# A change to a kernel

A Trainium2 kernel in Tile. Each change is traced through the code before it is run; then its result is given, and at the end why.

## The inputs

From the reference program:

~~~python
kernel_name = 'mk_sandwich_d1_jaxref_r8_fc04b2'
~~~

The reference program's inputs, by name, type and shape:

~~~text
L0_attn_hidden_states: float32 [4, 512, 256]
L0_attn_in_proj_w: float32 [1024, 256]
L0_attn_conv_w: float32 [512, 4]
L0_attn_conv_b: float32 [512]
L0_attn_x_proj_w: float32 [48, 512]
L0_attn_dt_proj_w: float32 [512, 16]
L0_attn_dt_proj_b: float32 [512]
L0_attn_A: float32 [512, 16]
L0_attn_D: float32 [512]
L0_attn_out_proj_w: float32 [256, 512]
L0_ffn_w_router: float32 [256, 16]
L0_ffn_we1: float32 [16, 256, 128]
L0_ffn_we3: float32 [16, 256, 128]
L0_ffn_we2: float32 [16, 128, 256]
L0_ffn_ws1: float32 [256, 512]
L0_ffn_ws3: float32 [256, 512]
L0_ffn_ws2: float32 [512, 256]
~~~

## The kernel

This version passes the check below. Lines that stand in the diff are not repeated here, as marked.

~~~python
from contextlib import ExitStack
import concourse.bass as bass
import concourse.tile as tile
from concourse import mybir
from concourse.bass import ts
from concourse.masks import make_identity
from concourse._compat import with_exitstack
F32 = mybir.dt.float32
AF = mybir.ActivationFunctionType
# ... lines 10 to 15 stand in the diff
R = 16
KC = 4
# ... lines 18 to 322 stand in the diff
    from concourse.bass_utils import run_bass_kernel_spmd
    v = {k: np.asarray(x) for k, x in inputs.items()}
    m, f = "L0_attn_", "L0_ffn_"
# ... lines 326 to 347 stand in the diff
        k: nc.dram_tensor(f"in_{k}", x.shape, mybir.dt.from_np(x.dtype), kind="ExternalInput").ap()
        for k, x in arrays.items()
    }
    out = nc.dram_tensor("out_x", (B, L, D), F32, kind="ExternalOutput").ap()
    with tile.TileContext(nc) as tc:
        mamba_then_moe(tc, aps, out)
    r = run_bass_kernel_spmd(nc, [{f"in_{k}": x for k, x in arrays.items()}], core_ids=[0])
    return r.results[0]["out_x"]
~~~

## The check

Each version is built for the chip and then run in the instruction-level simulator with its race detector on. The run must end, and the outputs must be finite and agree with the reference within bounds. A version can fail by a data race, a semaphore race, a deadlock, NaN or inf, wrong values, a read of memory that it has not written, or a refusal by the build. The simulator fills memory that was never written with NaN and refuses most reads of bytes that still belong to an earlier tile. Tile gives a tile its slot at its first write; tiles of one tag take their slots in the order in which the code first writes them, while other ready work may be reordered; a deadlock over slots is found when the kernel is built.

## Change 1, to the kernel above

~~~diff
--- before.py
+++ after.py
@@ -10,6 +10,7 @@
 ALU = mybir.AluOpType
 AX = mybir.AxisListType
 P = 128
+HP = P // 2
 B, L, D = 4, 512, 256
 DI = 512
 NS = 16
@@ -18,305 +19,528 @@
 E, H, HS = 16, 128, 512
 TOPK = 4
 EPS = 1e-5
-NI = L // P
-NT = B * NI
 CD = D // P
 CI = DI // P
-CH = HS // P
+U = 256
+NU = U // P
+UB = L // U
+N = B * UB
 SG = 2
 NG = NS // SG
+SB = 4
+CH = HS // H
+EX = CH + E
+EB = 4
+NB = EX // EB
+MS = R + 1 + 2 * NS
+SLOTS = CI * NG
 @with_exitstack
 def mamba_then_moe(ctx: ExitStack, tc: tile.TileContext, a: dict, out: bass.AP):
     nc = tc.nc
     V, S, G, T = nc.vector, nc.scalar, nc.gpsimd, nc.tensor
     PSUM = bass.MemoryType.PSUM
+    ctx.enter_context(tc.manual_schedule())
     const = ctx.enter_context(tc.tile_pool(name="const", bufs=1))
-    stat = ctx.enter_context(tc.tile_pool(name="stat", bufs=4))
-    x_all = const.tile([P, NT, D], F32, name="x_all")
-    x_in = a["x"].rearrange("b (i p) d -> p (b i) d", p=P)
-    out_v = out.rearrange("b (i p) d -> p (b i) d", p=P)
-    nc.sync.dma_start(out=x_all[:, 0:NI, :], in_=x_in[:, 0:NI, :])
+    stat = ctx.enter_context(tc.tile_pool(name="stat", bufs=6))
+    work = ctx.enter_context(tc.tile_pool(name="work", bufs=1))
+    dram = ctx.enter_context(tc.tile_pool(name="dram", bufs=3, space=bass.MemoryType.DRAM))
+    ps_e = ctx.enter_context(tc.tile_pool(name="ps_e", bufs=2, space=PSUM))
+    ps_y = ctx.enter_context(tc.tile_pool(name="ps_y", bufs=1, space=PSUM))
+    ps_o = ctx.enter_context(tc.tile_pool(name="ps_o", bufs=1, space=PSUM))
+    ps_h = ctx.enter_context(tc.tile_pool(name="ps_h", bufs=2, space=PSUM))
+    ps_g = ctx.enter_context(tc.tile_pool(name="ps_g", bufs=1, space=PSUM))
+    x_in = a["x"].rearrange("b (h i p) d -> p (b h) i d", p=P, i=NU)
+    out_v = out.rearrange("b (h i p) d -> p (b h) i d", p=P, i=NU)
+    xs = {}
+    def load_x(n):
+        xs[n] = work.tile([P, NU, D], F32, name="x", bufs=5)
+        nc.sync.dma_start(out=xs[n], in_=x_in[:, n])
+    load_x(0)
+    w_in = const.tile([P, CD, 2 * DI], F32, name="w_in")
+    w_in_v = a["w_in"].rearrange("(k p) e -> p k e", p=P)
+    nc.scalar.dma_start(out=w_in[:, :, 0:DI], in_=w_in_v[:, :, 0:DI])
+    chan = const.tile([P, CI, KC + 2 + NS], F32, name="chan")
+    nc.sync.dma_start(out=chan, in_=a["chan"].rearrange("(c p) k -> p c k", p=P))
+    w_x = const.tile([P, CI, MS], F32, name="w_x")
+    nc.sync.dma_start(out=w_x, in_=a["w_x"].rearrange("(c p) k -> p c k", p=P))
+    w_dt = const.tile([R + 1, DI], F32, name="w_dt")
+    nc.sync.dma_start(out=w_dt, in_=a["w_dt"])
+    one_row = const.tile([MS, 1], F32, name="one_row")
+    nc.sync.dma_start(out=one_row, in_=a["one_row"])
+    nc.scalar.dma_start(out=w_in[:, :, DI:], in_=w_in_v[:, :, DI:])
+    load_x(1)
+    w_out = const.tile([P, CI, D], F32, name="w_out")
+    nc.sync.dma_start(out=w_out, in_=a["w_out"].rearrange("(c p) d -> p c d", p=P))
+    w_r = const.tile([P, CD, E], F32, name="w_r")
+    nc.sync.dma_start(out=w_r, in_=a["w_router"].rearrange("(k p) e -> p k e", p=P))
     ident = const.tile([P, P], F32, name="ident")
     make_identity(nc, ident)
-    mhalf = const.tile([P, NI], F32, name="mhalf")
+    mhalf = const.tile([P, NU], F32, name="mhalf")
     G.memset(mhalf, -0.5)
-    def layer_norm_stats(srcs):
-        n = len(srcs)
-        mv = stat.tile([P, NI, 2], F32, name="mv")
+    fold = const.tile([P, HP], F32, name="fold")
+    G.tensor_tensor(fold, ident[:, 0:HP], ident[:, HP:P], ALU.add)
+    before_e = const.tile([P, E, E], F32, name="before_e")
+    G.memset(before_e, 1.0)
+    G.affine_select(
+        out=before_e, in_=before_e, compare_op=ALU.is_gt, fill=0.0, base=0,
+        pattern=[[1, E], [-1, E]], channel_multiplier=0,
+    )
+    carry = const.tile([P, CI, NG, SG], F32, name="carry")
+    tap = [[chan[:, c, k : k + 1] for k in range(KC)] for c in range(CI)]
+    conv_b = [chan[:, c, KC : KC + 1] for c in range(CI)]
+    d_skip = [chan[:, c, KC + 1 : KC + 2] for c in range(CI)]
+    a_state = [[chan[:, c, KC + 2 + s : KC + 3 + s] for s in range(NS)] for c in range(CI)]
+    def stats_of(srcs):
+        mv = stat.tile([P, NU, 2], F32, name="mv")
         for i, s in enumerate(srcs):
             st = stat.tile([P, 6], F32, name="st")
             V.bn_stats(st, s)
             V.bn_aggr(mv[:, i, :], st)
-        rstd = stat.tile([P, NI], F32, name="rstd")
-        var = mv[:, 0:n, 1:2].rearrange("p i o -> p (i o)")
-        G.tensor_scalar(rstd[:, 0:n], var, EPS, None, ALU.add)
-        G.tensor_tensor(rstd[:, 0:n], rstd[:, 0:n], mhalf[:, 0:n], ALU.pow)
-        return [(mv[:, i, 0:1], rstd[:, i : i + 1]) for i in range(n)]
-    def normalize(dst, src, mr):
-        V.tensor_scalar(dst, src, mr[0], mr[1], ALU.subtract, ALU.mult)
-    with ExitStack() as ph1:
-        wp = ph1.enter_context(tc.tile_pool(name="w1", bufs=1))
-        work = ph1.enter_context(tc.tile_pool(name="work", bufs=1))
-        dram = ph1.enter_context(tc.tile_pool(name="dram", bufs=2, space=bass.MemoryType.DRAM))
-        ps_a = ph1.enter_context(tc.tile_pool(name="ps_a", bufs=2, space=PSUM))
-        ps_y = ph1.enter_context(tc.tile_pool(name="ps_y", bufs=2, space=PSUM))
-        ps_g = ph1.enter_context(tc.tile_pool(name="ps_g", bufs=2, space=PSUM))
-        w_in = wp.tile([P, CD, 2 * DI], F32, name="w_in")
-        nc.scalar.dma_start(out=w_in, in_=a["w_in"].rearrange("(k p) e -> p k e", p=P))
-        chan = wp.tile([P, CI, KC + 3 + NS], F32, name="chan")
-        nc.sync.dma_start(out=chan, in_=a["chan"].rearrange("(c p) k -> p c k", p=P))
-        w_x = wp.tile([P, CI, R + 2 * NS], F32, name="w_x")
-        nc.sync.dma_start(out=w_x, in_=a["w_x"].rearrange("(c p) k -> p c k", p=P))
-        w_dt = wp.tile([R, DI], F32, name="w_dt")
-        nc.sync.dma_start(out=w_dt, in_=a["w_dt"])
-        w_out = wp.tile([P, CI, D], F32, name="w_out")
-        nc.sync.dma_start(out=w_out, in_=a["w_out"].rearrange("(c p) d -> p c d", p=P))
-        for b in range(1, B):
-            nc.sync.dma_start(out=x_all[:, ts(b, NI), :], in_=x_in[:, ts(b, NI), :])
-        conv_b = [chan[:, c, KC : KC + 1] for c in range(CI)]
-        dt_b = [chan[:, c, KC + 1 : KC + 2] for c in range(CI)]
-        d_skip = [chan[:, c, KC + 2 : KC + 3] for c in range(CI)]
-        a_state = [[chan[:, c, KC + 3 + s : KC + 4 + s] for s in range(NS)] for c in range(CI)]
-        taps = wp.tile([P, CI, KC, P], F32, name="taps")
-        for c in range(CI):
-            for k in range(KC):
-                V.tensor_scalar_mul(taps[:, c, k, :], ident, chan[:, c, k : k + 1])
-        live = {}
-        def before_scan(b):
-            tiles = [x_all[:, b * NI + i, :] for i in range(NI)]
-            mr = layer_norm_stats(tiles)
-            xn = work.tile([P, NI, D], F32, name="xn")
-            for i in range(NI):
-                normalize(xn[:, i, :], tiles[i], mr[i])
-            yield
-            xn_t = work.tile([P, CD, L], F32, name="xn_t")
+        return mv
+    def rstd_of(mv):
+        rstd = stat.tile([P, NU], F32, name="rstd")
+        G.tensor_scalar(rstd, mv[:, :, 1:2].rearrange("p i o -> p (i o)"), EPS, None, ALU.add)
+        G.tensor_tensor(rstd, rstd, mhalf, ALU.pow)
+        return rstd
+    def normalize(dst, srcs, mv, rstd):
+        for i, s in enumerate(srcs):
+            V.tensor_scalar(
+                dst[:, i, :], s, mv[:, i, 0:1], rstd[:, i : i + 1], ALU.subtract, ALU.mult
+            )
+    def tiles_of(t):
+        return [t[:, i, :] for i in range(NU)]
+    waiting = []
+    def silu_now():
+        for f in waiting:
+            f()
+        waiting.clear()
+    live = {}
+    pads = {}
+    bank = {"held": False}
+    def take(shape):
+        assert not bank["held"]
+        bank["held"] = True
+        return ps_g.tile(shape, F32, name="ps")
+    def free():
+        bank["held"] = False
+    def before(n):
+        steps = []
+        step = steps.append
+        q = {}
+        u = live[n] = {"xt": [], "gate": [], "dt": [], "u": [], "bt": [], "ct": []}
+        def stats():
+            q["mv"] = stats_of(tiles_of(xs[n]))
+            q["rstd"] = rstd_of(q["mv"])
+        def norm():
+            q["xn"] = work.tile([P, NU, D], F32, name="xn")
+            normalize(q["xn"], tiles_of(xs[n]), q["mv"], q["rstd"])
+        def transpose():
+            ps = q["ps"] = take([P, CD, U])
             for k in range(CD):
-                ps = ps_g.tile([P, L], F32, name="ps")
-                for i in range(NI):
-                    T.transpose(ps[:, ts(i, P)], xn[:, i, ts(k, P)], ident)
-                S.copy(xn_t[:, k, :], ps)
-                yield
-            def in_proj(m):
-                ps = ps_g.tile([P, L], F32, name="ps")
+                for i in range(NU):
+                    T.transpose(ps[:, k, ts(i, P)], q["xn"][:, i, ts(k, P)], ident)
+        def evict():
+            q["xn_t"] = work.tile([P, CD, U], F32, name="xn_t")
+            S.copy(q["xn_t"], q["ps"])
+            free()
+        step(stats), step(norm), step(transpose), step(evict)
+        def in_proj(m2):
+            def f():
+                ps = q["ps"] = take([P, 2, U])
+                for j in range(2):
+                    for k in range(CD):
+                        T.matmul(
+                            ps[:, j, :], w_in[:, k, ts(2 * m2 + j, P)], q["xn_t"][:, k, :],
+                            start=k == 0, stop=k == CD - 1,
+                        )
+            return f
+        def pad(m2):
+            def f():
+                xp = work.tile([P, 2, KC - 1 + U], F32, name="xp", bufs=4)
+                if n % UB:
+                    G.tensor_copy(xp[:, :, 0 : KC - 1], pads[m2][:, :, U:])
+                else:
+                    G.memset(xp[:, :, 0 : KC - 1], 0.0)
+                S.copy(xp[:, :, KC - 1 :], q["ps"])
+                pads[m2] = xp
+            return f
+        def conv(m2, j):
+            def f():
+                c, xp, acc = 2 * m2 + j, pads[m2], q["ps"][:, j, :]
+                if j == 0:
+                    q["xc"] = work.tile([P, 2, U], F32, name="xc", bufs=2)
+                V.tensor_scalar(acc, xp[:, j, KC - 1 :], tap[c][KC - 1], conv_b[c], ALU.mult, ALU.add)
+                for k in range(KC - 1):
+                    V.scalar_tensor_tensor(
+                        q["xc"][:, j, :] if k == KC - 2 else acc,
+                        xp[:, j, k : k + U], tap[c][k], acc, ALU.mult, ALU.add,
+                    )
+                if j == 1:
+                    xc = q["xc"]
+                    xt = work.tile([P, 2, U], F32, name="xt", bufs=4)
+                    u["xt"].append(xt)
+                    waiting.append(lambda: S.activation(xt, xc, AF.Silu))
+                    free()
+            return f
+        def gate(m2):
+            def f():
+                raw = work.tile([P, 2, U], F32, name="raw", bufs=2)
+                S.copy(raw, q["ps"])
+                free()
+                t = work.tile([P, 2, U], F32, name="gate", bufs=4)
+                u["gate"].append(t)
+                waiting.append(lambda: S.activation(t, raw, AF.Silu))
+            return f
+        for m2 in range(2):
+            step(in_proj(m2)), step(pad(m2)), step(conv(m2, 0)), step(conv(m2, 1))
+        for m2 in range(2):
+            step(in_proj(2 + m2)), step(gate(m2))
+        if n == 0:
+            step(silu_now)
+        silu_at = len(steps)
+        def x_proj():
+            assert not waiting
+            ps = q["ps"] = take([P, U])
+            for c in range(CI):
+                T.matmul(
+                    ps[0:MS, :], w_x[:, c, :], u["xt"][c // 2][:, c % 2, :], start=c == 0, stop=c == CI - 1
+                )
+        def ssm():
+            t = q["ssm"] = work.tile([MS, U], F32, name="ssm", bufs=2)
+            S.activation(t, q["ps"][0:MS, :], AF.Identity, bias=one_row)
+            free()
+            bc = q["bc"] = dram.tile([2 * NS, U], F32, name="bc")
+            nc.sync.dma_start(out=bc, in_=t[R + 1 :, :])
+        def dt_proj(m2):
+            def f():
+                ps = q["ps"] = take([P, 2, U])
+                for j in range(2):
+                    T.matmul(
+                        ps[:, j, :], w_dt[:, ts(2 * m2 + j, P)], q["ssm"][0 : R + 1, :], start=True, stop=True
+                    )
+            return f
+        def dt_raw():
+            q["raw"] = work.tile([P, 2, U], F32, name="raw", bufs=2)
+            S.copy(q["raw"], q["ps"])
+            free()
+        def softplus():
+            for src in (q["raw"], q["ps"]):
+                t = work.tile([P, 2, U], F32, name="dt", bufs=4)
+                S.activation(t, src, AF.Softplus)
+                u["dt"].append(t)
+            free()
+        def inputs():
+            for m2 in range(2):
+                t = work.tile([P, 2, U], F32, name="u", bufs=4)
+                G.tensor_tensor(t, u["dt"][m2], u["xt"][m2], ALU.mult)
+                u["u"].append(t)
+        def broadcast(g):
+            def f():
+                for lst, nm, r0 in ((u["bt"], "bt", 0), (u["ct"], "ct", NS)):
+                    t = work.tile([P, SB, U], F32, name=nm, bufs=NS // SB + 1)
+                    nc.sync.dma_start(
+                        out=t, in_=q["bc"][r0 + g * SB : r0 + (g + 1) * SB, :].partition_broadcast(P)
+                    )
+                    lst.append(t)
+            return f
+        step(x_proj), step(ssm), step(dt_proj(0)), step(dt_raw), step(dt_proj(1)), step(broadcast(0))
+        step(softplus), step(inputs)
+        for g in range(1, NS // SB):
+            step(broadcast(g))
+        return steps, silu_at
+    ys = {}
+    def fold_y(n, c):
+        def f():
+            t = ys.pop("sum")
+            y = ys["y"] = take([P, U])
+            for i in range(2):
+                T.matmul(y[i * HP : (i + 1) * HP, :], fold, t[:, i, :], start=True, stop=True)
+        return f
+    def close_y(n, c):
+        def f():
+            u = live[n]
+            xt, gate = u["xt"][c // 2][:, c % 2, :], u["gate"][c // 2][:, c % 2, :]
+            V.scalar_tensor_tensor(xt, xt, d_skip[c], ys.pop("y"), ALU.mult, ALU.add)
+            free()
+            G.tensor_tensor(gate, gate, xt, ALU.mult)
+        return f
+    expo, dbxs = {}, {}
+    def exps(k):
+        n, c, g = k // SLOTS, k // NG % CI, k % NG
+        if n == N:
+            return
+        h = expo[k] = ps_e.tile([P, SG, U], F32, name="h")
+        for j in range(SG):
+            S.activation(
+                h[:, j, :], live[n]["dt"][c // 2][:, c % 2, :], AF.Exp, scale=a_state[c][g * SG + j]
+            )
+    def inputs_of(k):
+        n, c, g = k // SLOTS, k // NG % CI, k % NG
+        if n == N:
+            return
+        t = dbxs[k] = work.tile([P, SG, U], F32, name="dbx", bufs=3)
+        ub = live[n]["u"][c // 2][:, c % 2, :].unsqueeze(1).to_broadcast([P, SG, U])
+        bt = live[n]["bt"][g * SG // SB][:, g * SG % SB : g * SG % SB + SG, :]
+        G.tensor_tensor(t, ub, bt, ALU.mult)
+    def scan(k):
+        n, c, g = k // SLOTS, k // NG % CI, k % NG
+        inputs_of(k + 2)
+        h, dbx = expo.pop(k), dbxs.pop(k)
+        for j in range(SG):
+            V.tensor_tensor_scan(
+                h[:, j, :], h[:, j, :], dbx[:, j, :], carry[:, c, g, j : j + 1] if n % UB else 0.0,
+                ALU.mult, ALU.add,
+            )
+        hc = work.tile([P, SG, U], F32, name="hc", bufs=3)
+        V.tensor_tensor(
+            hc, h, live[n]["ct"][g * SG // SB][:, g * SG % SB : g * SG % SB + SG, :], ALU.mult
+        )
+        if g == 0:
+            ys["q"] = ps_y.tile([P, 2, L], F32, name="yq")
+        yq = ys["q"]
+        for j in range(SG):
+            for i in range(2):
+                half = slice(i * HP, (i + 1) * HP)
+                T.matmul(
+                    yq[j * HP : (j + 1) * HP, i, 0:U], ident[half, half], hc[half, j, :],
+                    start=g == 0, stop=g == NG - 1,
+                )
+        if n % UB == 0:
+            S.copy(carry[:, c, g, :], h[:, :, U - 1])
+        exps(k + 2)
+        if g == NG - 1:
+            t = ys["sum"] = work.tile([P, 2, U], F32, name="ysum", bufs=2)
+            S.copy(t, yq[:, :, 0:U])
+    weights = {}
+    def load_w(m):
+        if m == N * NB:
+            return
+        t = weights[m] = work.tile([P, EB, 3 * D], F32, name="we", bufs=2)
+        nc.sync.dma_start(out=t, in_=a["we"][m % NB])
+    def after(n):
+        steps = []
+        step = steps.append
+        q = {}
+        def out_proj(i):
+            def f():
+                if i == 0:
+                    q["ps"] = take([P, NU, D])
+                for c in range(CI):
+                    T.matmul(
+                        q["ps"][:, i, :], live[n]["gate"][c // 2][:, c % 2, ts(i, P)], w_out[:, c, :],
+                        start=c == 0, stop=c == CI - 1,
+                    )
+            return f
+        def stats1():
+            q["mv"] = stats_of(tiles_of(q["ps"]))
+            q["rstd"] = rstd_of(q["mv"])
+        def norm1():
+            o = work.tile([P, NU, D], F32, name="o")
+            normalize(o, tiles_of(q["ps"]), q["mv"], q["rstd"])
+            free()
+            G.tensor_tensor(xs[n], xs[n], o, ALU.add)
+        def stats2():
+            q["mv"] = stats_of(tiles_of(xs[n]))
+            q["rstd"] = rstd_of(q["mv"])
+        def norm2():
+            q["xn"] = work.tile([P, NU, D], F32, name="xn2")
+            normalize(q["xn"], tiles_of(xs[n]), q["mv"], q["rstd"])
+        def transpose():
+            ps = q["ps"] = take([P, CD, U])
+            for k in range(CD):
+                for i in range(NU):
+                    T.transpose(ps[:, k, ts(i, P)], q["xn"][:, i, ts(k, P)], ident)
+        def evict():
+            q["xn_t"] = work.tile([P, CD, U], F32, name="xn_t2", bufs=2)
+            S.copy(q["xn_t"], q["ps"])
+            free()
+        def router():
+            ps = q["ps"] = take([P, NU, E])
+            for i in range(NU):
                 for k in range(CD):
-                    T.matmul(ps, w_in[:, k, ts(m, P)], xn_t[:, k, :], start=k == 0, stop=k == CD - 1)
-                return ps
-            xt, gate, dt = [], [], []
-            pads = {}
-            def conv_in(c):
-                xp = work.tile([P, KC - 1 + L], F32, name="xp", bufs=2)
-                G.memset(xp[:, 0 : KC - 1], 0.0)
-                S.copy(xp[:, KC - 1 :], in_proj(c))
-                pads[c] = xp
-            def conv(c):
-                xp = pads.pop(c)
-                ps = ps_g.tile([P, L], F32, name="ps")
-                for k in range(KC):
-                    T.matmul(ps, taps[:, c, k, :], xp[:, k : k + L], start=k == 0, stop=k == KC - 1)
-                t = work.tile([P, L], F32, name="xt", bufs=6)
-                S.activation(t, ps, AF.Silu, bias=conv_b[c])
-                xt.append(t)
-            conv_in(0)
-            yield
-            for c in range(CI):
-                if c + 1 < CI:
-                    conv_in(c + 1)
-                conv(c)
-                yield
-            ps = ps_g.tile([P, L], F32, name="ps")
-            for c in range(CI):
-                T.matmul(ps[0 : R + 2 * NS, :], w_x[:, c, :], xt[c], start=c == 0, stop=c == CI - 1)
-            ssm = work.tile([R + 2 * NS, L], F32, name="ssm", bufs=2)
-            V.tensor_copy(ssm, ps[0 : R + 2 * NS, :])
-            bc = dram.tile([2 * NS, L], F32, name="bc")
-            nc.sync.dma_start(out=bc, in_=ssm[R:, :])
-            yield
-            for c in range(CI):
-                t = work.tile([P, L], F32, name="gate", bufs=8)
-                S.activation(t, in_proj(CI + c), AF.Silu)
-                gate.append(t)
-                yield
-            bt, ct = [], []
-            for g in range(NG):
-                for what, lst, r0 in (("bt", bt, 0), ("ct", ct, NS)):
-                    t = work.tile([P, SG, L], F32, name=what, bufs=NG + 1)
-                    nc.sync.dma_start(out=t, in_=bc[r0 + g * SG : r0 + (g + 1) * SG, :].partition_broadcast(P))
-                    lst.append(t)
-            for c in range(CI):
-                ps = ps_g.tile([P, L], F32, name="ps")
-                T.matmul(ps, w_dt[:, ts(c, P)], ssm[0:R, :], start=True, stop=True)
-                t = work.tile([P, L], F32, name="dt", bufs=6)
-                S.activation(t, ps, AF.Softplus, bias=dt_b[c])
-                dt.append(t)
-                if c % 2:
-                    yield
-            live[b] = (xt, gate, dt, bt, ct)
-        def scan(b, c, steps):
-            xt, gate, dt, bt, ct = live[b]
-            u = work.tile([P, L], F32, name="u", bufs=2)
-            G.tensor_tensor(u, dt[c], xt[c], ALU.mult)
-            ub = u.unsqueeze(1).to_broadcast([P, SG, L])
-            y = ps_y.tile([P, L], F32, name="y")
-            for g in range(NG):
-                h = ps_a.tile([P, SG, L], F32, name="h")
-                for j in range(SG):
-                    S.activation(h[:, j, :], dt[c], AF.Exp, scale=a_state[c][g * SG + j])
-                dbx = work.tile([P, SG, L], F32, name="dbx", bufs=2)
-                G.tensor_tensor(dbx, ub, bt[g], ALU.mult)
-                for j in range(SG):
-                    V.tensor_tensor_scan(h[:, j, :], h[:, j, :], dbx[:, j, :], 0.0, ALU.mult, ALU.add)
-                hc = work.tile([P, SG, L], F32, name="hc", bufs=2)
-                V.tensor_tensor(hc, h, ct[g], ALU.mult)
-                for j in range(SG):
                     T.matmul(
-                        y, ident, hc[:, j, :], start=g == 0 and j == 0, stop=g == NG - 1 and j == SG - 1
+                        ps[:, i, :], q["xn_t"][:, k, ts(i, P)], w_r[:, k, :], start=k == 0, stop=k == CD - 1
                     )
-                next(steps, None)
-            V.scalar_tensor_tensor(xt[c], xt[c], d_skip[c], y, ALU.mult, ALU.add)
-            G.tensor_tensor(gate[c], gate[c], xt[c], ALU.mult)
-        def after_scan(b):
-            gate = live.pop(b)[1]
-            for half in range(NI // 2):
-                ps = ps_g.tile([P, 2, D], F32, name="ps")
-                for i in range(2):
-                    for c in range(CI):
+        def row(t):
+            return t.unsqueeze(2).to_broadcast([P, NU, E])
+        def logits():
+            lg = q["lg"] = stat.tile([P, NU, E], F32, name="lg")
+            red = q["red"] = stat.tile([P, NU], F32, name="red")
+            V.tensor_copy(lg, q["ps"])
+            free()
+            V.tensor_reduce(red, lg, AX.X, ALU.max)
+            V.tensor_tensor(lg, lg, row(red), ALU.subtract)
+            S.activation(lg, lg, AF.Exp)
+        def rank():
+            lg = q["lg"]
+            p_j = lg.unsqueeze(2).to_broadcast([P, NU, E, E])
+            p_e = lg.unsqueeze(3).to_broadcast([P, NU, E, E])
+            gt = work.tile([P, NU, E, E], F32, name="gt")
+            V.tensor_tensor(gt, p_j, p_e, ALU.is_gt)
+            eq = work.tile([P, NU, E, E], F32, name="eq")
+            V.tensor_tensor(eq, p_j, p_e, ALU.is_equal)
+            V.tensor_tensor(eq, eq, before_e.unsqueeze(1).to_broadcast([P, NU, E, E]), ALU.mult)
+            V.tensor_tensor(gt, gt, eq, ALU.add)
+            q["gt"] = gt
+        def choose():
+            lg, red = q["lg"], q["red"]
+            rk = stat.tile([P, NU, E], F32, name="rk")
+            V.tensor_reduce(rk, q["gt"], AX.X, ALU.add)
+            V.scalar_tensor_tensor(lg, rk, TOPK - 0.5, lg, ALU.is_lt, ALU.mult)
+            V.tensor_reduce(red, lg, AX.X, ALU.add)
+            V.reciprocal(red, red)
+            V.tensor_scalar_mul(red, red, TOPK / (TOPK + 1))
+            V.tensor_tensor(lg, lg, row(red), ALU.mult)
+        def turn():
+            ps = q["ps"] = take([P, U])
+            for i in range(NU):
+                T.transpose(ps[0:E, ts(i, P)], q["lg"][:, i, :], ident)
+        def weigh():
+            t = work.tile([E, U], F32, name="cw_t")
+            S.copy(t, q["ps"][0:E, :])
+            free()
+            cw = dram.tile([E, U], F32, name="cw")
+            nc.sync.dma_start(out=cw, in_=t)
+            q["cw"] = []
+            for m in range(E // EB):
+                t = work.tile([P, EB, U], F32, name="cwb", bufs=4)
+                nc.sync.dma_start(out=t, in_=cw[m * EB : (m + 1) * EB, :].partition_broadcast(P))
+                q["cw"].append(t)
+        chain = [stats2, norm2, transpose, evict, router, logits, rank, choose, turn, weigh]
+        step(out_proj(0)), step(out_proj(1)), step(stats1), step(norm1)
+        for f in chain[:4]:
+            step(f)
+        def hidden(m, w, j2):
+            def f():
+                if m == 0 and w == 0 and j2 == 0:
+                    q["h"] = {}
+                ps = q["h"][w, j2] = ps_h.tile([P, 2, U], F32, name="hid")
+                for j in range(2):
+                    for k in range(CD):
                         T.matmul(
-                            ps[:, i, :], gate[c][:, ts(2 * half + i, P)], w_out[:, c, :],
-                            start=c == 0, stop=c == CI - 1,
+                            ps[:, j, :], weights[n * NB + m][:, 2 * j2 + j, ts(2 * w + k, P)],
+                            q["xn_t"][:, k, :], start=k == 0, stop=k == CD - 1,
                         )
-                mr = layer_norm_stats([ps[:, i, :] for i in range(2)])
-                for i in range(2):
-                    t = b * NI + 2 * half + i
-                    o = work.tile([P, D], F32, name="o", bufs=2)
-                    normalize(o, ps[:, i, :], mr[i])
-                    G.tensor_tensor(x_all[:, t, :], x_all[:, t, :], o, ALU.add)
-                yield
-        def chain(*gens):
-            for g in gens:
-                yield from g
-        for _ in before_scan(0):
-            pass
-        for b in range(B):
-            steps = chain(
-                *([after_scan(b - 1)] if b > 0 else []), *([before_scan(b + 1)] if b + 1 < B else [])
+            return f
+        def silus(m):
+            def f():
+                q["s"] = []
+                for j2 in range(2):
+                    s = work.tile([P, 2, U], F32, name="s", bufs=3)
+                    S.activation(s, q["h"][0, j2], AF.Silu)
+                    q["s"].append(s)
+                silu_now()
+            return f
+        def product(m, j2):
+            def f():
+                g = work.tile([P, 2, U], F32, name="g", bufs=5)
+                if m == 0:
+                    V.scalar_tensor_tensor(
+                        g, q["h"][1, j2], 1.0 / (TOPK + 1), q["s"][j2], ALU.mult, ALU.mult
+                    )
+                else:
+                    V.tensor_tensor(g, q["h"][1, j2], q["s"][j2], ALU.mult)
+                    G.tensor_tensor(g, g, q["cw"][m - 1][:, 2 * j2 : 2 * j2 + 2, :], ALU.mult)
+                q["g", m, j2] = g
+            return f
+        def down(m, j2):
+            def f():
+                if m == 0 and j2 == 0:
+                    q["o"] = ps_o.tile([P, NU, D], F32, name="po")
+                g = q.pop(("g", m, j2))
+                for j in range(2):
+                    e = EB * m + 2 * j2 + j
+                    for i in range(NU):
+                        T.matmul(
+                            q["o"][:, i, :], g[:, j, ts(i, P)], weights[n * NB + m][:, 2 * j2 + j, 2 * D :],
+                            start=e == 0 and i == 0, stop=e == EX - 1, skip_group_check=True,
+                        )
+                if j2 == 1:
+                    load_w(n * NB + m + 2)
+            return f
+        rest = iter(chain[4:])
+        def also():
+            f = next(rest, None)
+            if f:
+                step(f)
+        for m in range(NB):
+            step(hidden(m, 0, 0))
+            if m:
+                step(down(m - 1, 0))
+            else:
+                also()
+            step(hidden(m, 0, 1))
+            if m == 0:
+                also()
+            step(silus(m))
+            if m:
+                step(down(m - 1, 1))
+            else:
+                also()
+            step(hidden(m, 1, 0))
+            if m == 0:
+                also()
+            step(product(m, 0))
+            step(hidden(m, 1, 1))
+            if m == 0:
+                also()
+            step(product(m, 1))
+            if m == 0:
+                also()
+        step(down(NB - 1, 0)), step(down(NB - 1, 1))
+        def finish():
+            q["mv"] = stats_of(tiles_of(q["o"]))
+            q["rstd"] = rstd_of(q["mv"])
+        def store():
+            o = work.tile([P, NU, D], F32, name="o")
+            normalize(o, tiles_of(q["o"]), q["mv"], q["rstd"])
+            G.tensor_tensor(o, o, xs[n], ALU.add)
+            nc.sync.dma_start(out=out_v[:, n], in_=o)
+        step(finish), step(store)
+        return steps
+    def spread(steps, first, last):
+        return [(first + i * (last - first) // len(steps), f) for i, f in enumerate(steps)]
+    load_w(0), load_w(1)
+    for f in before(0)[0]:
+        f()
+    for k in range(2):
+        exps(k), inputs_of(k)
+    for n in range(N):
+        folds = []
+        for c in range(CI - 1):
+            folds += [((c + 1) * NG, fold_y(n, c)), ((c + 1) * NG + 1, close_y(n, c))]
+        streams = [folds]
+        if n > 0:
+            streams.append(
+                [(0, fold_y(n - 1, CI - 1)), (1, close_y(n - 1, CI - 1))] + spread(after(n - 1), 2, SLOTS)
             )
-            for c in range(CI):
-                scan(b, c, steps if c > 0 else iter(()))
-            for _ in steps:
-                pass
-        for _ in after_scan(B - 1):
-            pass
-    wp = ctx.enter_context(tc.tile_pool(name="w2", bufs=1))
-    work = ctx.enter_context(tc.tile_pool(name="work2", bufs=2))
-    ps_h = ctx.enter_context(tc.tile_pool(name="ps_h", bufs=2, space=PSUM))
-    ps_o = ctx.enter_context(tc.tile_pool(name="ps_o", bufs=2, space=PSUM))
-    w_r = wp.tile([P, CD, E], F32, name="w_r")
-    nc.sync.dma_start(out=w_r, in_=a["w_router"].rearrange("(k p) e -> p k e", p=P))
-    ws1 = wp.tile([P, CD, HS], F32, name="ws1")
-    nc.sync.dma_start(out=ws1, in_=a["ws1"].rearrange("(k p) h -> p k h", p=P))
-    ws3 = wp.tile([P, CD, HS], F32, name="ws3")
-    nc.sync.dma_start(out=ws3, in_=a["ws3"].rearrange("(k p) h -> p k h", p=P))
-    ws2 = wp.tile([P, CH, D], F32, name="ws2")
-    nc.sync.dma_start(out=ws2, in_=a["ws2"].rearrange("(c p) d -> p c d", p=P))
-    we1, we3, we2 = [], [], []
-    for e0 in range(0, E, 2):
-        t1 = wp.tile([P, 2, CD, H], F32, name=f"we1_{e0}")
-        nc.sync.dma_start(out=t1, in_=a["we1"][e0 : e0 + 2].rearrange("e (k p) h -> p (e k) h", p=P))
-        t3 = wp.tile([P, 2, CD, H], F32, name=f"we3_{e0}")
-        nc.sync.dma_start(out=t3, in_=a["we3"][e0 : e0 + 2].rearrange("e (k p) h -> p (e k) h", p=P))
-        t2 = wp.tile([P, 2, D], F32, name=f"we2_{e0}")
-        nc.sync.dma_start(out=t2, in_=a["we2"][e0 : e0 + 2].rearrange("e p d -> p e d"))
-        for j in range(2):
-            we1.append(t1[:, j])
-            we3.append(t3[:, j])
-            we2.append(t2[:, j])
-    before = wp.tile([P, E, E], F32, name="before")
-    G.memset(before, 1.0)
-    G.affine_select(
-        out=before, in_=before, compare_op=ALU.is_gt, fill=0.0, base=0,
-        pattern=[[1, E], [-1, E]], channel_multiplier=0,
-    )
-    xn_t = wp.tile([P, CD, B * L], F32, name="xn_t2")
-    logits = wp.tile([P, NT, E], F32, name="logits")
-    cw = wp.tile([P, NT, E], F32, name="cw")
-    for b in range(B):
-        tiles = [x_all[:, b * NI + i, :] for i in range(NI)]
-        mr = layer_norm_stats(tiles)
-        xn = work.tile([P, NI, D], F32, name="xn2")
-        for i in range(NI):
-            normalize(xn[:, i, :], tiles[i], mr[i])
-        for k in range(CD):
-            ps = ps_h.tile([P, L], F32, name="h1")
-            for i in range(NI):
-                T.transpose(ps[:, ts(i, P)], xn[:, i, ts(k, P)], ident)
-            S.copy(xn_t[:, k, ts(b, L)], ps)
-        ps = ps_h.tile([P, NI, E], F32, name="h3")
-        for i in range(NI):
-            for k in range(CD):
-                T.matmul(
-                    ps[:, i, :], xn_t[:, k, ts(b * NI + i, P)], w_r[:, k, :], start=k == 0, stop=k == CD - 1
-                )
-        V.tensor_copy(logits[:, ts(b, NI), :], ps)
-    def row(t):
-        return t.unsqueeze(2).to_broadcast([P, NT, E])
-    red = wp.tile([P, NT], F32, name="red")
-    V.tensor_reduce(red, logits, AX.X, ALU.max)
-    V.tensor_tensor(logits, logits, row(red), ALU.subtract)
-    S.activation(logits, logits, AF.Exp)
-    V.tensor_reduce(red, logits, AX.X, ALU.add)
-    V.reciprocal(red, red)
-    V.tensor_tensor(logits, logits, row(red), ALU.mult)
-    rank = wp.tile([P, NT, E], F32, name="rank")
-    for b in range(B):
-        p = logits[:, ts(b, NI), :]
-        p_j = p.unsqueeze(2).to_broadcast([P, NI, E, E])
-        p_e = p.unsqueeze(3).to_broadcast([P, NI, E, E])
-        gt = work.tile([P, NI, E, E], F32, name="gt")
-        V.tensor_tensor(gt, p_j, p_e, ALU.is_gt)
-        eq = work.tile([P, NI, E, E], F32, name="eq")
-        V.tensor_tensor(eq, p_j, p_e, ALU.is_equal)
-        V.tensor_tensor(eq, eq, before.unsqueeze(1).to_broadcast([P, NI, E, E]), ALU.mult)
-        V.tensor_tensor(gt, gt, eq, ALU.add)
-        V.tensor_reduce(rank[:, ts(b, NI), :], gt, AX.X, ALU.add)
-    V.scalar_tensor_tensor(cw, rank, TOPK - 0.5, logits, ALU.is_lt, ALU.mult)
-    V.tensor_reduce(red, cw, AX.X, ALU.add)
-    V.reciprocal(red, red)
-    V.tensor_scalar_mul(red, red, TOPK / (TOPK + 1))
-    V.tensor_tensor(cw, cw, row(red), ALU.mult)
-    def hidden(dst, w1, w3, b):
-        h1 = ps_h.tile([P, L], F32, name="h1")
-        h3 = ps_h.tile([P, L], F32, name="h3")
-        for ps, w in ((h1, w1), (h3, w3)):
-            for k in range(CD):
-                T.matmul(ps, w[:, k, :], xn_t[:, k, ts(b, L)], start=k == 0, stop=k == CD - 1)
-        s = work.tile([P, L], F32, name="s")
-        S.activation(s, h1, AF.Silu)
-        V.tensor_tensor(dst, h3, s, ALU.mult)
-    for b in range(B):
-        acc = work.tile([P, NI, D], F32, name="acc")
-        gs = work.tile([P, CH, L], F32, name="gs")
-        for c in range(CH):
-            hidden(gs[:, c, :], ws1[:, :, ts(c, P)], ws3[:, :, ts(c, P)], b)
-        ps = ps_o.tile([P, NI, D], F32, name="po")
-        for i in range(NI):
-            for c in range(CH):
-                T.matmul(ps[:, i, :], gs[:, c, ts(i, P)], ws2[:, c, :], start=c == 0, stop=c == CH - 1)
-        S.mul(acc, ps, 1.0 / (TOPK + 1))
-        for e in range(E):
-            g = work.tile([P, L], F32, name="g")
-            hidden(g, we1[e], we3[e], b)
-            ps = ps_o.tile([P, NI, D], F32, name="po")
-            for i in range(NI):
-                T.matmul(ps[:, i, :], g[:, ts(i, P)], we2[e], start=True, stop=True)
-            for i in range(NI):
-                V.scalar_tensor_tensor(
-                    acc[:, i, :], ps[:, i, :], cw[:, b * NI + i, e : e + 1], acc[:, i, :], ALU.mult, ALU.add
-                )
-        mr = layer_norm_stats([acc[:, i, :] for i in range(NI)])
-        for i in range(NI):
-            normalize(acc[:, i, :], acc[:, i, :], mr[i])
-            G.tensor_tensor(acc[:, i, :], acc[:, i, :], x_all[:, b * NI + i, :], ALU.add)
-        nc.sync.dma_start(out=out_v[:, ts(b, NI), :], in_=acc)
+        if n + 1 < N:
+            steps, cut = before(n + 1)
+            streams.append(spread(steps[:cut], 0, 16))
+            if n == 0:
+                streams[-1].append((16, silu_now))
+            at = len(steps) - NS // SB + 1
+            streams[-1] += spread(steps[cut:at], 18, 25)
+            streams[-1] += [(SLOTS - NG + SB // SG * (g + 1) - 1, f) for g, f in enumerate(steps[at:])]
+        for k in range(SLOTS + 1):
+            if k < SLOTS:
+                scan(n * SLOTS + k)
+            if k == 0 and n + 2 < N:
+                load_x(n + 2)
+            more = True
+            while more:
+                more = False
+                for i, st in enumerate(streams):
+                    while st and (st[0][0] <= k or k == SLOTS) and bank.get("by", i) == i:
+                        bank["by"] = i
+                        st.pop(0)[1]()
+                        if not bank["held"]:
+                            bank.pop("by")
+                        more = True
+        assert not any(streams)
+    fold_y(N - 1, CI - 1)(), close_y(N - 1, CI - 1)()
+    for f in after(N - 1):
+        f()
 def kernel(**inputs):
     import numpy as np
     import concourse.bacc as bacc
@@ -326,22 +550,33 @@
     arrays = {
         "x": v[m + "hidden_states"],
         "w_in": v[m + "in_proj_w"].T,
-        "w_x": v[m + "x_proj_w"].T,
-        "w_dt": v[m + "dt_proj_w"].T,
+        "w_x": np.insert(v[m + "x_proj_w"].T, R, 0.0, axis=1),
+        "one_row": np.eye(MS, 1, -R, dtype=np.float32),
+        "w_dt": np.concatenate([v[m + "dt_proj_w"].T, v[m + "dt_proj_b"][None]]),
         "w_out": v[m + "out_proj_w"].T,
         "chan": np.concatenate(
             [
                 v[m + "conv_w"],
                 v[m + "conv_b"][:, None],
-                v[m + "dt_proj_b"][:, None],
                 v[m + "D"][:, None],
                 v[m + "A"],
             ],
             axis=1,
         ),
     }
-    for n in ("w_router", "we1", "we3", "we2", "ws1", "ws3", "ws2"):
-        arrays[n] = v[f + n]
+    arrays["w_router"] = v[f + "w_router"]
+    def up(w, ws):
+        w = np.concatenate([ws.reshape(D, CH, H).transpose(1, 0, 2), w])
+        return w.reshape(EX, CD, P, H).transpose(0, 2, 1, 3).reshape(EX, P, CD * H)
+    we = np.concatenate(
+        [
+            up(v[f + "we1"], v[f + "ws1"]),
+            up(v[f + "we3"], v[f + "ws3"]),
+            np.concatenate([v[f + "ws2"].reshape(CH, H, D), v[f + "we2"]]),
+        ],
+        axis=2,
+    )
+    arrays["we"] = we.reshape(NB, EB, P, 3 * D).transpose(0, 2, 1, 3)
     arrays = {k: np.ascontiguousarray(x) for k, x in arrays.items()}
     nc = bacc.Bacc("TRN2", target_bir_lowering=False, num_devices=1)
     aps = {
~~~

### Trace

1. Hunks in order.
 - Constants: U=256, NU=2, UB=2, N=8, EX=20, EB=4, NB=5, MS=49, SLOTS=32.
 - Pools: `manual_schedule()`; `const`, `stat` bufs 6, `work`, `dram` bufs 3, five PSUM pools, all open for the whole kernel.
 - `before(n)`: norm, in-projection, convolution with its accumulator in PSUM, x-projection, dt, broadcasts.
 - `scan`: `h` in PSUM, `carry` between units, half-array matmuls into `yq`, then `fold`.
 - `after(n)`: out-projection, router, experts in `po`, store.
 - The main loop interleaves lists of steps around one shared bank (`take`/`free`).
 - Host: a zero column in `w_x`, `one_row`, a bias row in `w_dt`, and packed `we`.

2. PSUM space. `h` [P,2,256] takes 2 KiB, two buffers: 2 banks. `yq` [P,2,512] takes 2. `po` takes 1, `hid` 2, `ps` 1. That is 8 of 8; it fits exactly.

3. Do two row tiles write one bank in `scan`? `yq[j*HP:(j+1)*HP, i, 0:U]` with `ident[half, half]`: row half i always goes to bank i (each i spans 512 fp32, one bank), and j selects the output partitions. The Trainium skill's PSUM page warns that row tiles must not share a bank; here they do not. Start flags at g==0 clear only their own bank and quadrants. `fold` holds 1 where p%64==m, so y[64i+m] = yq[m,i] + yq[64+m,i], the sum over both j. Closed.

4. `down`: `start=e == 0 and i == 0` over one bank. The first matmul clears the whole bank's bits, so i=1 at e=0 finds clear bits and overwrites; later experts add. The columns are disjoint. Closed.

5. Bank hand-over: can `assert not bank["held"]` or `assert not waiting` fire? `after` has 61 steps at 2+i*30//61; `before` has 16 steps before the cut, at k=i.
 - k=2: `out_proj` holds; `norm1` frees at 3, then transpose and evict of `before` run.
 - k=5 to 7: convolution holds. After it frees at 7, router, logits and `silus(0)` run.
 - k=8: `fold_y` holds, `close_y` frees at 9.
 - k=11: after the second convolution frees, `turn` and `weigh` run.
 - k=15: the last `gate` appends to `waiting`. k=16 and 17: fold and close.
 - k=18: `silus(2)` is step 33, 2+990//61=18, and stream 1 is served before stream 2, so `silu_now` empties `waiting` before `x_proj`.
 - For n=0, `(16, silu_now)` is executed at k=17, after the fold releases. Both asserts hold.

6. Are inputs of the next unit made before use? `steps[cut:at]` are 8 steps at 18,18,19,20,21,22,23,24. `scan(30)` calls `inputs_of(32)` and `exps(32)`, which need u, dt and bt[0] of n+1; all are emitted by 24. Closed.

7. Slot order. `bt`/`ct` have five buffers and four tiles per unit, so broadcast(1) needs the first tile of unit n free; it is due at 24+2-1=25, after `scan(25)`, the last reader of the first `ct` tile; the first `bt` tile is last read earlier, by `inputs_of(25)`. Broadcasts 2 and 3 come at 27 and 29. `xt` and `gate` of n+1 are first written at silu time, after `close_y(n-1,3)` and `out_proj` of n-1. `dbx` has three live tiles, three buffers. `hid`: `silus` reads both tiles before the next pair. `load_w` after `down(4,1)` of n=7 gets 41, not 40, so one unused load of block 41%5=1 is issued; in bounds, with a freed slot. No slot cycle found.

8. Values. `one_row` puts 1 at row 16, where `w_x` has its zero column, and `w_dt` row 16 is the bias. Only a DMA reads from partition 17. `pads[m2][:, :, U:]` are the last three columns of the previous half, used for odd n. `carry` is written at even n before odd n reads it. Softmax without its sum cancels in the top-4 normalisation; the shared blocks take 1/5. `we` packs w1, w3, w2 as `ts(2*w+k,P)` and `2*D:` read them. Values agree.

9. Operands. Each VectorE instruction has at most one PSUM input (for example `acc`, `h`, `ys["y"]`, `hid`); GpSimd touches SBUF only.

10. SBUF space, bytes per partition, rounded to 32.
 - `const`: w_in 8192, chan 352, w_x 800, w_dt 2048, one_row 32, w_out 4096, w_r 128, ident 512, mhalf 32, fold 256, before_e 1024, carry 256: 17728.
 - `stat`: mv 32, rstd 32, st 32, lg 128, red 32, rk 128, times 6: 2304.
 - `work`: x 10240, xn 2048, xn_t 2048, xp 8320, xc 4096, xt 8192, raw 4096, gate 8192, ssm 2048, dt 8192, u 8192, bt 20480, ct 20480: 106624.
 - Then dbx 6144, hc 6144, ysum 4096, we 24576, o 2048, xn2 2048, xn_t2 4096, gt 2048, eq 2048, cw_t 1024, cwb 16384, s 6144, g 10240: 87040, so `work` is 193664.
 - Total 213696.

11. Limit. The Trainium skill's SBUF page gives 224 KiB active less 16 KiB of DMA descriptor scratch, about 208 KiB: 212992. The total is 704 above it. Without any rounding it drops by 532 to 213164, still 172 above. No pool closes early: all are entered on `ctx`, and no tag is shared beyond those already counted once (`o`, `raw`).

12. Weighing. Scheduling, PSUM and values close on the printed lines. The space total exceeds the stated size by a few hundred bytes and would be met at build, before anything runs. The margin is small and the page writes "about", so some doubt remains; the forecast is a refusal for lack of SBUF.

Verdict before the run: the build refuses it (chance of passing: 39 in 100).

### Result

The version was refused by the build.

~~~text
ValueError: Not enough space for pool "work" with 189.125 kb per partition, max_allocated=0 in MemoryType.SB. There was 188.28125 kb per partition left
  Pool allocated at kernel.py:45
  line 588, in kernel: mamba_then_moe(tc, aps, out)
~~~

## Trying a fix

Steps 10 and 11 found this. Step 10's `work` total of 193664 bytes is the message's 189.125 kb; 188.28125 kb is 192800, so 864 bytes are lacking. `xp` holds four buffers, but only three tiles are live when `pad` writes one; dropping the fourth frees 2080.

~~~diff
--- before.py
+++ after.py
@@ -157,5 +157,5 @@
         def pad(m2):
             def f():
-                xp = work.tile([P, 2, KC - 1 + U], F32, name="xp", bufs=4)
+                xp = work.tile([P, 2, KC - 1 + U], F32, name="xp", bufs=3)
                 if n % UB:
                     G.tensor_copy(xp[:, :, 0 : KC - 1], pads[m2][:, :, U:])
~~~

`work` falls to 191584 bytes, 1216 under the 192800 left. With three buffers, when a new `xp` is written, the tile written three pads earlier has its convolution and copy of the last three columns already emitted; the previous tile of the same `m2` is two pads back and, for odd n, stays until its last three columns are copied. So no slot cycle arises. What remains is a fault after allocation that the refusal hid, in the scheduling, accumulation or values. Chance of passing: 83 in 100.

The patched version passed the check.

The run confirms that the pools now fit and that the check passes; the patched version was not run on a chip. The patch cures the overflow for the check. It gives up one spare `xp` buffer. By the code `x` with `bufs=4` would also free 2048 bytes, since `load_x(n + 2)` follows the store of unit n-2; no run tested that.

## Why change 1 failed

The deciding rule, that a pool must fit in what is left of a partition, comes from the message; the SBUF page of the Trainium skill gives only about 208 KiB usable. Before the change, the two phases did not hold their working space at the same time: the first `work` pool and `w1` closed with `ph1` before `w2` and `work2` opened. Now all pools are entered on `ctx`, and none is given back before `work` is placed.

On a chip. The build refuses this version, so no program exists and nothing reaches a chip.

The trace in hindsight. The forecast of a refusal was right, and steps 10 and 11 decided it. Step 6 is off by one in a detail: at k=24 `fold_y(n, 2)` takes the bank first and keeps it until `close_y` at 25, so `inputs`, due at 24, emits `u` at k=25; that is still before `scan(30)`, so its conclusion stands. Step 11's 704 bytes is measured against the page's "about 208 KiB"; the message's own shortfall is 864, and the printed lines do not show where the 160 between them go. The result settles the doubt in step 12 over that approximate limit. The closings of steps 2 to 9 were not run in this version; the patched version, differing only in `bufs` of `xp`, passed.

To carry over. When a change merges phases, or adds tiles or buffers to pools that are open together, add every tag's padded bytes times `bufs` and compare the sum with the SBUF left; near the limit, one extra buffer of a single tag can decide the build.
